# Shorter tail: late shared-expert outputs and leftover part adds reordered, quarter-height mask matmuls, earlier end padding

A Trainium2 kernel in raw Bass, reviewed for correctness before it was run.

## The reference

~~~python
import numpy as np
import jax
import jax.numpy as jnp
def _softmax(x, axis=-1):
    return jax.nn.softmax(x, axis=axis)
def _gelu(x):
    return jax.nn.gelu(x, approximate=True)
def _silu(x):
    return jax.nn.silu(x)
def _sigmoid(x):
    return jax.nn.sigmoid(x)
def _layernorm(x, axis=-1, eps=1e-05):
    m = jnp.mean(x, axis=axis, keepdims=True)
    v = jnp.var(x, axis=axis, keepdims=True)
    return (x - m) / jnp.sqrt(v + eps)
def _scatter_add(tgt, idx, src, axis=0):
    return tgt.at[idx].add(src)
def _segment_sum(src, seg, n):
    return jax.ops.segment_sum(src, seg, n)
kernel_name = 'mk_flamingo_gated_d1_seqx_r4_0a0707'
def setup_inputs(seed: int=0):
    np.random.seed(seed)
    _w = jnp.asarray
    def _rec_inputs():
        import jax
        import jax.numpy as jnp
        _rk = jax.random.key(seed)
        x = 7.22e-05 + 1 * jax.random.normal(jax.random.fold_in(_rk, 1), (4, 1024, 256), jnp.float32)
        _lenS = 1024 - jax.random.randint(jax.random.fold_in(_rk, 7), (4,), 0, max(1, 1024 // 4) + 1, jnp.int32)
        _lenS2 = 154 - jax.random.randint(jax.random.fold_in(_rk, 8), (4,), 0, max(1, 154 // 4) + 1, jnp.int32)
        _ctx_768P = jax.random.normal(jax.random.fold_in(_rk, 11), (4, 16, 192), jnp.float32)
        _ctx_768c = jax.random.dirichlet(jax.random.fold_in(_rk, 511), 0.3 * jnp.ones((16,), jnp.float32), (4, 154))
        _ctx_768t = jnp.einsum('bsk,bkd->bsd', _ctx_768c, _ctx_768P)
        _ctx_768t = _ctx_768t * jax.lax.rsqrt(jnp.mean(jnp.square(_ctx_768t)) + 1e-12) * 0.953939
        ctx_768 = -0.000191848 + 0.999787 * (_ctx_768t + 0.3 * jax.random.normal(jax.random.fold_in(_rk, 611), (4, 154, 192), jnp.float32))
        _validS = jnp.arange(1024)[None, :] < _lenS[:, None]
        _validS2 = jnp.arange(154)[None, :] < _lenS2[:, None]
        _causal = jnp.tril(jnp.ones((1024, 1024), dtype=bool))
        mask_BxS2_bk0 = jnp.logical_not(jnp.broadcast_to(_validS2[:, :], (4, 154)))
        _g = jax.random.normal(jax.random.fold_in(_rk, 9001), (2, 1), jnp.float32)
        _g = jnp.sign(_g) * jnp.maximum(jnp.abs(_g), 1.0) + (_g == 0) * 1.0
        g_xattn = _g[0]
        g_ffn = _g[1]
        return (x, ctx_768, mask_BxS2_bk0, g_xattn, g_ffn)
    x, ctx_768, mask_BxS2_bk0, g_xattn, g_ffn = _rec_inputs()
    def _L0_xattn_setup():
        import jax, jax.numpy as jnp
        import numpy as np
        HEADS = 8
        DIM_HEAD = 64
        QUERY_DIM = 256
        CONTEXT_DIM = 192
        INNER = HEADS * DIM_HEAD
        key = jax.random.key(seed)
        ks = jax.random.split(key, 8)
        b, n, j = (4, 512, 512)
        x = jax.random.normal(ks[0], (b, n, QUERY_DIM), dtype=jnp.float32)
        context = jax.random.normal(ks[1], (b, j, CONTEXT_DIM), dtype=jnp.float32)
        mask = jax.random.randint(ks[2], (b, j), 0, 2).astype(jnp.bool_)
        W_q = jax.random.normal(ks[3], (QUERY_DIM, INNER), dtype=jnp.float32) / np.sqrt(QUERY_DIM)
        W_k = jax.random.normal(ks[4], (CONTEXT_DIM, INNER), dtype=jnp.float32) / np.sqrt(CONTEXT_DIM)
        W_v = jax.random.normal(ks[5], (CONTEXT_DIM, INNER), dtype=jnp.float32) / np.sqrt(CONTEXT_DIM)
        W_o = jax.random.normal(ks[6], (INNER, QUERY_DIM), dtype=jnp.float32) / np.sqrt(INNER)
        b_o = jax.random.normal(ks[7], (QUERY_DIM,), dtype=jnp.float32) * 0.01
        return {'x': x, 'context': context, 'mask': mask, 'W_q': W_q, 'W_k': W_k, 'W_v': W_v, 'W_o': W_o, 'b_o': b_o}
    _L0_xattn_all = _L0_xattn_setup()
    _L0_xattn_in = {k: v for k, v in _L0_xattn_all.items() if k in ('W_q', 'W_k', 'W_v', 'W_o', 'b_o')}
    del _L0_xattn_all
    def _L0_ffn_setup():
        import jax, jax.numpy as jnp
        import numpy as np
        HIDDEN = 256
        MOE_INTER = 128
        SHARED_INTER = 512
        N_EXPERTS = 32
        TOP_K = 6
        N_GROUP = 8
        TOPK_GROUP = 4
        ROUTED_SCALE = 2.5
        def _relu2(x):
            return jnp.square(jax.nn.relu(x))
        def _router(x, gate_w, e_bias):
            T = x.shape[0]
            logits = x.astype(jnp.float32) @ gate_w.astype(jnp.float32).T
            scores = jax.nn.sigmoid(logits)
            sc = scores + e_bias[None, :]
            g = sc.reshape(T, N_GROUP, N_EXPERTS // N_GROUP)
            group_scores = jax.lax.top_k(g, 2)[0].sum(-1)
            group_idx = jax.lax.top_k(group_scores, TOPK_GROUP)[1]
            group_mask = jnp.zeros_like(group_scores).at[jnp.arange(T)[:, None], group_idx].set(1.0)
            score_mask = jnp.repeat(group_mask, N_EXPERTS // N_GROUP, axis=1)
            masked = jnp.where(score_mask > 0, sc, 0.0)
            topk_idx = jax.lax.stop_gradient(jax.lax.top_k(masked, TOP_K)[1])
            topk_w = jnp.take_along_axis(scores, topk_idx, axis=1)
            topk_w = topk_w / (topk_w.sum(-1, keepdims=True) + 1e-20)
            topk_w = topk_w * ROUTED_SCALE
            return (topk_idx, topk_w)
        if __name__ == '__main__':
            out = reference(**setup_inputs())
            print(out.shape, out.dtype)
        key = jax.random.key(seed)
        ks = jax.random.split(key, 6)
        s = 0.02
        return {'hidden_states': jax.random.normal(ks[0], (2, 256, HIDDEN), jnp.float32), 'gate_w': jax.random.normal(ks[1], (N_EXPERTS, HIDDEN), jnp.float32) * s, 'e_bias': jnp.zeros((N_EXPERTS,), jnp.float32), 'up_w': jax.random.normal(ks[2], (N_EXPERTS, MOE_INTER, HIDDEN), jnp.float32) * s, 'down_w': jax.random.normal(ks[3], (N_EXPERTS, HIDDEN, MOE_INTER), jnp.float32) * s, 'shared_up_w': jax.random.normal(ks[4], (SHARED_INTER, HIDDEN), jnp.float32) * s, 'shared_down_w': jax.random.normal(ks[5], (HIDDEN, SHARED_INTER), jnp.float32) * s}
    _L0_ffn_all = _L0_ffn_setup()
    _L0_ffn_in = {k: v for k, v in _L0_ffn_all.items() if k in ('gate_w', 'e_bias', 'up_w', 'down_w', 'shared_up_w', 'shared_down_w')}
    del _L0_ffn_all
    return {'x': x, 'ctx_768': ctx_768, 'mask_BxS2_bk0': mask_BxS2_bk0, 'g_xattn': g_xattn, 'g_ffn': g_ffn, 'L0_xattn_W_q': _L0_xattn_in['W_q'], 'L0_xattn_W_k': _L0_xattn_in['W_k'], 'L0_xattn_W_v': _L0_xattn_in['W_v'], 'L0_xattn_W_o': _L0_xattn_in['W_o'], 'L0_xattn_b_o': _L0_xattn_in['b_o'], 'L0_ffn_gate_w': _L0_ffn_in['gate_w'], 'L0_ffn_e_bias': _L0_ffn_in['e_bias'], 'L0_ffn_up_w': _L0_ffn_in['up_w'], 'L0_ffn_down_w': _L0_ffn_in['down_w'], 'L0_ffn_shared_up_w': _L0_ffn_in['shared_up_w'], 'L0_ffn_shared_down_w': _L0_ffn_in['shared_down_w']}
def reference(x, ctx_768, mask_BxS2_bk0, g_xattn, g_ffn, L0_xattn_W_q, L0_xattn_W_k, L0_xattn_W_v, L0_xattn_W_o, L0_xattn_b_o, L0_ffn_gate_w, L0_ffn_e_bias, L0_ffn_up_w, L0_ffn_down_w, L0_ffn_shared_up_w, L0_ffn_shared_down_w):
    import jax
    import jax.numpy as jnp
    def _L0_xattn_ref(x, context, mask, W_q, W_k, W_v, W_o, b_o):
        import jax, jax.numpy as jnp
        import numpy as np
        HEADS = 8
        DIM_HEAD = 64
        QUERY_DIM = 256
        CONTEXT_DIM = 192
        INNER = HEADS * DIM_HEAD
        b, n, _ = x.shape
        j = context.shape[1]
        scale = DIM_HEAD ** (-0.5)
        q = (x @ W_q).reshape(b, n, HEADS, DIM_HEAD)
        k = (context @ W_k).reshape(b, j, HEADS, DIM_HEAD)
        v = (context @ W_v).reshape(b, j, HEADS, DIM_HEAD)
        sim = jnp.einsum('bihd,bjhd->bhij', q, k) * scale
        max_neg = -jnp.finfo(sim.dtype).max
        sim = jnp.where(mask[:, None, None, :], sim, max_neg)
        attn = jax.nn.softmax(sim, axis=-1)
        out = jnp.einsum('bhij,bjhd->bihd', attn, v).reshape(b, n, INNER)
        return out @ W_o + b_o
    def _L0_ffn_ref(hidden_states, gate_w, e_bias, up_w, down_w, shared_up_w, shared_down_w):
        import jax, jax.numpy as jnp
        import numpy as np
        HIDDEN = 256
        MOE_INTER = 128
        SHARED_INTER = 512
        N_EXPERTS = 32
        TOP_K = 6
        N_GROUP = 8
        TOPK_GROUP = 4
        ROUTED_SCALE = 2.5
        def _relu2(x):
            return jnp.square(jax.nn.relu(x))
        def _router(x, gate_w, e_bias):
            T = x.shape[0]
            logits = x.astype(jnp.float32) @ gate_w.astype(jnp.float32).T
            scores = jax.nn.sigmoid(logits)
            sc = scores + e_bias[None, :]
            g = sc.reshape(T, N_GROUP, N_EXPERTS // N_GROUP)
            group_scores = jax.lax.top_k(g, 2)[0].sum(-1)
            group_idx = jax.lax.top_k(group_scores, TOPK_GROUP)[1]
            group_mask = jnp.zeros_like(group_scores).at[jnp.arange(T)[:, None], group_idx].set(1.0)
            score_mask = jnp.repeat(group_mask, N_EXPERTS // N_GROUP, axis=1)
            masked = jnp.where(score_mask > 0, sc, 0.0)
            topk_idx = jax.lax.stop_gradient(jax.lax.top_k(masked, TOP_K)[1])
            topk_w = jnp.take_along_axis(scores, topk_idx, axis=1)
            topk_w = topk_w / (topk_w.sum(-1, keepdims=True) + 1e-20)
            topk_w = topk_w * ROUTED_SCALE
            return (topk_idx, topk_w)
        if __name__ == '__main__':
            out = reference(**setup_inputs())
            print(out.shape, out.dtype)
        B, S, H = hidden_states.shape
        x = hidden_states.reshape(-1, H)
        T = x.shape[0]
        topk_idx, topk_w = _router(x, gate_w, e_bias)
        combine = jnp.zeros((T, N_EXPERTS), topk_w.dtype).at[jnp.arange(T)[:, None], topk_idx].add(topk_w)
        h = _relu2(jnp.einsum('th,eih->tei', x, up_w))
        h = h * combine[:, :, None]
        moe_out = jnp.einsum('tei,ehi->th', h, down_w)
        shared = _relu2(x @ shared_up_w.T) @ shared_down_w.T
        return (moe_out + shared).reshape(B, S, H)
    x = x + jnp.tanh(g_xattn[0]) * _L0_xattn_ref(_layernorm(x, axis=-1), ctx_768, mask_BxS2_bk0, L0_xattn_W_q, L0_xattn_W_k, L0_xattn_W_v, L0_xattn_W_o, L0_xattn_b_o)
    x = x + jnp.tanh(g_ffn[0]) * _L0_ffn_ref(_layernorm(x, axis=-1), L0_ffn_gate_w, L0_ffn_e_bias, L0_ffn_up_w, L0_ffn_down_w, L0_ffn_shared_up_w, L0_ffn_shared_down_w)
    return x
_drawn_inputs = setup_inputs
def setup_inputs(seed=0):
    import zlib
    import numpy as np
    out = dict(_drawn_inputs(seed))
    spreads = {'L0_ffn_e_bias': (0.0, 0.374)}
    factors = {'L0_xattn_b_o': 8.0, 'L0_ffn_gate_w': 3.297, 'L0_ffn_up_w': 2.71}
    for name, (base, spread) in spreads.items():
        noise = np.random.default_rng([zlib.crc32(name.encode()), seed]).standard_normal(out[name].shape)
        drawn = base * np.exp(spread * noise) if base else spread * noise
        out[name] = jnp.asarray(drawn.astype(out[name].dtype))
    for name, factor in factors.items():
        out[name] = (out[name] * factor).astype(out[name].dtype)
    return out
~~~

## The kernel before

This version passed the check below.

Parts that the change does not touch are left out, as marked.

~~~python
from contextlib import ExitStack
import concourse.bass as bass
from concourse import mybir
F32 = mybir.dt.float32
BF16 = mybir.dt.bfloat16
I32 = mybir.dt.int32
U32 = mybir.dt.uint32
U8 = mybir.dt.uint8
ALU = mybir.AluOpType
ACT = mybir.ActivationFunctionType
AX_X = mybir.AxisListType.X
P = 128
EPS = 1e-5
BIG = 3.0e38
MASKED = 2.0 ** 100
RSQRT_MAGIC = 1597463007.0
ROUTED_SCALE = 2.5
N_TOK, D = 4096, 256
NB, J = 4, 154
NH, DH, INNER = 8, 64, 512
KC, MC = D // P, INNER // P
NE, NG, GE, TOPG, TOPK = 32, 8, 4, 4, 6
NT = N_TOK // P
TB = 4
NBLK = NT // TB
JP = 160
NCH = NH * JP // P
N_WIN = 8
BANK_H = (3, 2, 3)
BANK_0 = (0, 3, 5)
HALVES = ((0, 4), (1, 5), (2, 6), (3, 7))
REGION = N_TOK + P
N_TILES = 224
N_PAIRS = N_TILES // 2
DUMMY = NE * REGION
WIN = P + J + P
V_SIZE = N_WIN * P
V_AT = NT * D
K_AT = V_AT + NB * V_SIZE
PROB_AT = K_AT + MC * NB * J
Q_AT = PROB_AT + NCH * P
ATT_AT = Q_AT + MC * P
TAIL = NE * 512
RING_BANKS = (0, 1, 2, 3, 4, 5, 7)
FIRST_Q = 11
HEAD_ORDER = ((0, 0), (1, 1), (0, 1), (1, 2), (2, 2), (3, 3), (2, 3), (3, 4), (4, 5), (5, 6), (4, 6), (5, 7), (6, 7),
              (7, 8), (6, 8), (7, 9))
C_EYE, C_IOTA, C_BASE, C_TRI, C_CUM, C_TILE, C_EXP, C_SEG, C_PAD, C_DST = 0, 128, 160, 192, 320, 448, 672, 673, 674, 675
C_UP = C_DST + TB * TOPK
PAUSE = 320
R_ID, R_W, R_TO, R_BASE, ROW = D, D + TOPK, D + 2 * TOPK, D + 3 * TOPK, D + 3 * TOPK + 2
GAP, FULL = 5, 3
DVE_NORM = tuple(t for t in range(10, NT) if t % 4 in (2, 3))
ACT_NORM = tuple(t for t in range(10, NT) if t % 4 in (0, 1))
ROW_0 = DUMMY - TOPK * N_TOK
EARLY, EARLY_PAIRS, XT_EARLY = 8, 8, 6
SEG_END = (EARLY, EARLY, 12, 16, 20, 24, 28, 30, 31, NT)
NSEG = len(SEG_END)
NTAB = -(-NSEG // 4)
C_ALL = C_UP + 4 * NTAB
TABLES = [(4 * a, min(4, NSEG - 4 * a) * NE) for a in range(NTAB)]
DONE = [-(-((TOPK * P * t + NE * (P - 1)) // P) // 2) for t in SEG_END[:-1]]
assert (TOPK * P * EARLY - NE * (P - 1)) // P >= 2 * EARLY_PAIRS
PART_READY = {0: DONE[1], 8: DONE[2], 12: DONE[3], 16: DONE[4], 20: DONE[5], 24: DONE[6]}
PART_LOAD = {DONE[1] + 5 + 12 * t // 5: t for t in range(24)}
PART_LOAD.update({DONE[6] + 5 + 2 * i: 24 + i for i in range(4)})
STORED = sum(p + 13 < N_PAIRS for p in PART_LOAD)
N_EARLY, N_LAST = len(PART_LOAD), NT - SEG_END[6]
ROWS_T, UP, DOWN = 1, 3, 5
LATE = [(i, s) for i in range(FULL, NBLK) for s in range(8) if i >= GAP or s >= 4][:-TB]
SHARED_STEP = {1 + 27 * k // 7: task for k, task in enumerate(LATE)}
def flamingo_block(nc, x, x_t, ctx_t, mask, g_xattn, g_ffn, w_q, w_k, w_v, w_o, b_o, gate_t, e_bias,
                   w_sh, w_moe, consts, out):
    x_tiles = x.rearrange("(t p) d -> p t d", p=P)
    out_tiles = out.rearrange("(t p) d -> t p d", p=P)
    rows = nc.dram_tensor("routed_rows", [DUMMY + NE * P + P, ROW], F32, kind="Internal").ap()
    parts = nc.dram_tensor("token_parts", [TOPK * N_TOK + N_TILES * P, D], F32, kind="Internal").ap()
    part_tiles = parts[0:TOPK * N_TOK, :].rearrange("(t p k) d -> t p (k d)", p=P, k=TOPK)
    with ExitStack() as ctx:
        def sb(name, shape, dt):
            return ctx.enter_context(nc.sbuf_tensor(name, shape, dt))
        def sem(name):
            return ctx.enter_context(nc.semaphore(name))
        ps = ctx.enter_context(nc.psum_tensor("ps", [P, 8, 512], F32))
        x_all = sb("x_all", [P, NT, D], F32)
        big = sb("big", [P, TAIL + 4 * TB * P + TB * ROW + 432], F32)
        xt_in = big[:, 0:V_AT].rearrange("p (t c n) -> p t c n", t=NT, c=KC)
        v_all = [big[:, V_AT + b * V_SIZE:V_AT + (b + 1) * V_SIZE] for b in range(NB)]
# ... lines 89 to 111 left out
        st2 = sb("st2", [P, 6], F32)
        mask_bf = sb("mask_bf", [P, NB, J], BF16)
        mv2 = sb("mv2", [P, 2 * TB, 2], F32)
        rstd2 = sb("rstd2", [P, TB], F32)
# ... lines 116 to 246 left out
        s_dn2 = sem("late_shared_out_psum")
        s_acc2 = sem("late_shared_added")
        s_lg = sem("logits_psum")
        s_le = sem("logits_exp")
# ... lines 251 to 279 left out
        def normed_blk(b):
            return norm_sets[b % 3 if b < NBLK - 1 else 3]
        def normed(t):
            return normed_blk(t // TB)[:, t % TB, :]
        def x2t_bank(b, j):
            return 5 if j == 0 else 6 if b < NBLK - 1 else 4
        def xt(p):
            return xt_early[p % 2] if p < XT_EARLY else xt_late[:, p % 2, :]
        block = ctx.enter_context(nc.Block())
        def map_groups():
# ... lines 290 to 296 left out
        def saved(eng, g):
            return (g + 2) // 2 if eng == 0 else (g + 1) // 2
        @block.sync
        def _(sp):
# ... lines 301 to 308 left out
            load_x_t(0)
            sp.dma_start(wo, w_o).then_inc(s_wo, 16)
            for i in range(1, 4):
                load_x(i)
                load_x_t(i)
            sp.wait_ge(s_ready, 1)
            sp.dma_start(rows[DUMMY:DUMMY + NE * P, :].rearrange("(t p) d -> p t d", p=P),
                         pad_row[:].unsqueeze(1).broadcast_to([P, NE, ROW])).then_inc(s_zf, 16)
            sp.dma_start(w_shared[:], w_sh).then_inc(s_sh, 16)
            for i in range(2):
                sp.wait_ge(s_hq, NT // 2 * (i + 1))
                sp.dma_start(w_exp[:, 8 * i:8 * i + 8, :], w_moe[:, 8 * i:8 * i + 8, :]).then_inc(s_we[i], 16)
            sp.wait_ge(s_av, NT)
            sp.dma_start(w_exp[:, 16:NE, :], w_moe[:, 16:NE, :]).then_inc(s_we[2], 16)
            sp.wait_ge(s_end, 1)
            regs = [[sp.alloc_register(f"sp_row_{i}_{j}") for j in range(4)] for i in range(4)]
            def pad_ends(q):
                sp.load(regs[q % 4], end_i[0:1, 4 * q:4 * q + 4])
                for j in range(4):
                    at = sp.snap(regs[q % 4][j], min_val=0, max_val=DUMMY)
                    sp.dma_start(rows[bass.ds(at, P), :], pad_row[:]).then_inc(s_zf, 16)
            for q in range(4):
                pad_ends(q)
            for i in range(EARLY // TB):
                sp.wait_ge(s_sca[i], 16 * 24)
            sp.wait_ge(s_row, 1)
            sp.wait_ge(s_up, 4 * 4)
            def load_rows(p):
                if p % 2 == 0:
                    sp.load(regs[p // 2 % 4], row_i[0:1, 2 * p:2 * p + 4])
                if p >= 6:
                    sp.wait_ge(s_step, ROWS_T + p - 6)
                    sp.wait_ge(s_pick, (p - 6) // 2 + 1)
                for j in range(2):
                    at = sp.snap(regs[p // 2 % 4][p % 2 * 2 + j], min_val=0, max_val=DUMMY + NE * P)
                    sp.dma_start(ring[:, p % 6, j, :], rows[bass.ds(at, P), :]).then_inc(s_ld[p % 6], 16)
            def store(t):
                sp.wait_ge(s_fin, t + 1)
                sp.dma_start(out_tiles[t], x_all[:, t, :]).then_inc(s_st, 16)
            for p in range(N_PAIRS):
                if p == 2048 // (2 * ROW):
                    sp.wait_ge(s_up, 4 * 5)
                if p == 6:
                    for q in range(4, NE // 4):
                        pad_ends(q)
                if p == EARLY_PAIRS:
                    for i in range(3):
                        sp.wait_ge(s_sca[i], 16 * 24 * len(range(i, NBLK, 3)))
                    sp.wait_ge(s_zf, 16 * (NE + 1))
                load_rows(p)
                if p - 13 in PART_LOAD:
                    store(PART_LOAD[p - 13])
            sp.wait_ge(s_step, DOWN + N_PAIRS - 1)
            for i in range(N_LAST):
                t = NT - N_LAST + i
                if t in SEG_END:
                    done = DONE[SEG_END.index(t) + 1] if t < SEG_END[-2] else N_PAIRS
                    for j in range(8):
                        sp.wait_ge(s_ys[j], 32 * -(-(done - j) // 8))
                sp.dma_start(sums[:, i, :, :].rearrange("p k d -> p (k d)"), part_tiles[NT - N_LAST + i]).then_inc(s_pl2[i], 16)
            for t in range(STORED, NT - N_LAST):
                store(t)
            sp.wait_ge(s_st, 16 * NT)
        @block.gpsimd
        def _(pool):
# ... lines 374 to 392 left out
            def normalise(T):
                pool.wait_ge(s_rs, T + 1)
                p3 = prob[T % 3].rearrange("p (h j) -> p h j", h=NH)[:, :, 0:J]
                nc.gpsimd.tensor_tensor(p3, p3, rsum[:, T % 2, :].unsqueeze(2).broadcast_to([P, NH, J]),
                                        ALU.mult).then_inc(s_pn, 1)
            paused = [0]
            def pause():
                if paused[0]:
                    pool.wait_ge(s_pause, paused[0])
                else:
                    pool.wait_ge(s_xb, NT)
                paused[0] += 1
                nc.gpsimd.memset(bias_o[:].bitcast(BF16)[:, 0:PAUSE], 0.0).then_inc(s_pause, 1)
            def scatter(i):
                t, k = i // TOPK, i % TOPK
                if t % TB == 0 and k == 0:
                    pool.wait_ge(s_slot, t // TB + 1)
                nc.gpsimd.indirect_dma_start(
                    rows, bass.IndirectOffsetOnAxis(ap=slots[:, t, k:k + 1], axis=0), normed(t), None
                ).then_inc(s_sca[t // TB % 3], 16)
            def slot_step(T, k):
                if k == 0:
                    pool.wait_ge(s_hq, T + 2)
                elif k == 1 and T < NT:
                    pool.wait_ge(s_sc, T + 1)
                elif k == 2:
# ... lines 419 to 438 left out
            bound = pool.to_reg(TOPK * N_TOK - 1)
            for p in range(N_PAIRS):
                pool.wait_ge(s_ey[p % 2], p // 2 + 1)
                pool.wait_ge(s_step, min(DOWN + p + 2, N_PAIRS + 4))
                for j in range(2):
                    nc.gpsimd.indirect_dma_start(
                        parts, bass.IndirectOffsetOnAxis(ap=place[:, p // 2 % 8, p % 2 * 2 + j:p % 2 * 2 + j + 1], axis=0),
                        y_sb[p % 8][:, j * D:(j + 1) * D], None,
                        bounds_check=bound, oob_is_err=False).then_inc(s_ys[p % 8], 16)
        @block.scalar
        def _(act):
            A = nc.scalar
# ... lines 451 to 459 left out
            act.dma_start(gate_w[:], gate_t).then_inc(s_const, 16)
            act.dma_start(mask_u8, mask.rearrange("b j -> (b j)").partition_broadcast(P)).then_inc(s_mrow, 16)
            act.wait_ge(s_const, 16 * 6)
            A.activation(tanh_g[:], gates[:], ACT.Tanh).then_inc(s_tanh, 1)
# ... lines 464 to 467 left out
            for g, (kind, b, n) in enumerate(groups):
# ... lines 469 to 477 left out
                if kind == "k":
                    A.activation(k_all[:, n, 2 * b * J:2 * (b + 1) * J], ps[:, bank, 0:2 * J], ACT.Copy,
                                 scale=DH ** -0.5).then_inc(s_ma, 1)
                else:
                    A.activation(v_all[b][:, 512 * n:512 * n + 512], ps[:, bank, :], ACT.Copy).then_inc(s_ma, 1)
# ... lines 483 to 516 left out
            def hidden_late(i, s):
                act.wait_ge(s_up, 4 * i + s + 1)
                if s == 0:
                    act.wait_ge(s_dn2, 4 * (i - FULL))
                h = h_late[:, s, :]
                A.activation(h, ps[:, 4, :], ACT.Relu).then_inc(s_relu, 1)
# ... lines 523 to 535 left out
            for T in range(NT + 3):
# ... lines 537 to 558 left out
                if T - 1 in ACT_NORM:
                    normalise(T - 1)
                if T % 4 == 3 and T >= 7:
                    logits_exp((T - 7) // 4)
            act.wait_ge(s_av, NT)
# ... lines 564 to 609 left out
            for p in range(2):
                save_rows_t(p)
                copy_up(p)
            for p in range(N_PAIRS + 2):
                if p + 2 < N_PAIRS:
                    save_rows_t(p + 2)
                    copy_up(p + 2)
                if p >= 2 and p % 2 == 0:
                    save_out(p - 2)
                if p in SHARED_STEP and SHARED_STEP[p][1] < 4:
                    hidden_late(*SHARED_STEP[p])
                if p in PART_LOAD:
                    load_parts(PART_LOAD[p])
            for t in range(NT - N_LAST, NT):
                act.wait_ge(s_fin, t + 1)
                act.dma_start(out_tiles[t], x_all[:, t, :]).then_inc(s_st, 16)
        @block.vector
        def _(dve):
            V = nc.vector
            def newton(var, y, a, half, tmp):
                V.tensor_scalar(a, var, EPS, None, ALU.add)
                V.tensor_scalar(half, var, EPS, -0.5, ALU.add, ALU.mult)
                dve.drain()
                V.tensor_scalar(tmp.bitcast(I32), a.bitcast(I32), 1, None, ALU.logical_shift_right)
                dve.drain()
                V.tensor_scalar(y.bitcast(I32), tmp.bitcast(I32), -1.0, RSQRT_MAGIC, ALU.mult, ALU.add)
                dve.drain()
                for _ in range(3):
                    V.tensor_tensor(a, y, y, ALU.mult)
                    dve.drain()
                    V.tensor_tensor(a, a, half, ALU.mult)
                    dve.drain()
                    V.scalar_tensor_tensor(y, a, 1.5, y, ALU.add, ALU.mult)
                    dve.drain()
            dve.wait_ge(s_const, 16 * 6)
            dve.wait_ge(s_tanh, 1)
            dve.wait_ge(s_mrow, 16)
            V.tensor_scalar(mask_bf[:].rearrange("p b j -> p (b j)"), mask_u8, -1.0, MASKED / DH, ALU.add, ALU.mult).then_inc(s_mask, 1)
            V.tensor_copy(tri_bf[:], cst[:, C_TRI:C_TRI + P])
            V.tensor_scalar(bias_o[:], bias_o[:], tanh_g[:, 0:1], None, ALU.mult)
            dve.wait_ge(s_clr, 1)
            V.memset(pad_row[:, R_BASE:R_BASE + 1], 1.0).then_inc(s_ready, 1)
            def stats(t):
                dve.wait_ge(s_x[t // 8], 16)
                for i in range(2):
                    ins = V.bn_stats(st1[:, t % 4 + i, :], x_all[:, t + i, :])
                ins.then_inc(s_var, 1)
                dve.drain()
                for i in range(2):
                    V.bn_aggr(mv1[:, t + i, :], st1[:, t % 4 + i, :])
            def norm_in_scale(a, b):
                dve.drain()
                n = slice(a, b)
                newton(mv1[:, n, 1], rstd1[:, n], nwt[:, 0, n], nwt[:, 1, n], nwt[:, 2, n])
            for g, (kind, b, n) in enumerate(groups):
                if g % 2 == 0:
                    continue
                bank = RING_BANKS[g % 7]
                dve.wait_ge(s_mp, g + 1)
                if kind == "k":
                    V.tensor_scalar(k_all[:, n, 2 * b * J:2 * (b + 1) * J], ps[:, bank, 0:2 * J], DH ** -0.5, None,
                                    ALU.mult).then_inc(s_mv, 1)
                else:
                    V.tensor_copy(v_all[b][:, 512 * n:512 * n + 512], ps[:, bank, :]).then_inc(s_mv, 1)
                if g == 3:
# ... lines 675 to 685 left out
            def maxima(T, q):
                if q == 0:
                    dve.wait_ge(s_sc, T + 1)
                h, n = BANK_0[q], BANK_H[q]
                V.tensor_reduce(nmax[:, T % 2, h:h + n], ps[:, q, 0:n * J].rearrange("p (a j) -> p a j", a=n),
                                op=ALU.max, axis=AX_X, negate=True)
            def scale_maxima(T, a, b):
                dve.drain()
# ... lines 694 to 697 left out
            def normalise(T):
                p3 = prob[T % 3].rearrange("p (h j) -> p h j", h=NH)[:, :, 0:J]
                V.tensor_tensor(p3, p3, rsum[:, T % 2, :].unsqueeze(2).broadcast_to([P, NH, J]), ALU.mult).then_inc(s_pnv, 1)
            def residual_add(T):
                dve.wait_ge(s_av, T + 1)
# ... lines 703 to 709 left out
            def norm_out(b):
# ... lines 711 to 752 left out
                for i in range(TB):
                    T = TB * b + i
                    V.tensor_scalar(normed(T)[:, 0:D], x_all[:, T, :], mv[:, i, 0:1], rstd2[:, i:i + 1],
                                    ALU.subtract, ALU.mult).then_inc(s_xn2, 1)
            def add_shared(i, h):
                dve.wait_ge(s_dn, 2 * i + h + 1)
                x2 = x_all[:, TB * i + 2 * h:TB * i + 2 * h + 2, :].rearrange("p t d -> p (t d)")
                V.scalar_tensor_tensor(x2, ps[:, 6 + h, :], tanh_g[:, 1:2], x2, ALU.mult, ALU.add).then_inc(s_acc, 1)
            def add_late(t):
                dve.wait_ge(s_dn2, t - TB * FULL + 1)
                V.scalar_tensor_tensor(x_all[:, t, :], ps[:, 5, t % 2 * D:(t % 2 + 1) * D], tanh_g[:, 1:2], x_all[:, t, :],
                                       ALU.mult, ALU.add).then_inc(s_acc2, 1)
            first, other, low, chosen = [grp[:, i, :, :] for i in range(4)]
            def router_scores(b):
# ... lines 767 to 811 left out
            def router_slots(b):
                dve.wait_ge(s_rk, b + 1)
                V.tensor_tensor(key[:], ps[:, 5, 0:P].rearrange("p (t e) -> p t e", t=TB),
                                base_e.unsqueeze(1).broadcast_to([P, TB, NE]), ALU.add).then_inc(s_rkr, 1)
                V.tensor_reduce(run_d[:], sel[:].rearrange("p t e -> p e t"), op=ALU.add, axis=AX_X)
                if TB * b + 2 in SEG_END:
# ... lines 818 to 924 left out
            for a, (_, n) in enumerate(TABLES):
                V.tensor_scalar(skip_m[0:n, a * P:(a + 1) * P], skip[0:n, a:a + 1].broadcast_to([n, P]), float(P),
                                cst[0:n, C_SEG:C_SEG + 1], ALU.mult, ALU.add)
                V.tensor_scalar(inside[0:n, a, 0:N_TILES], cst[0:n, C_TILE:C_TILE + N_TILES], excl[0:n, a:a + 1], None, ALU.is_ge)
# ... lines 929 to 939 left out
            def pick_rows(q):
# ... lines 941 to 944 left out
                r = ring[:, 2 * q % 6:2 * q % 6 + 2, :, :].rearrange("p a j d -> p (a j) d")
                V.tensor_tensor(is_e[:], r[:, :, R_ID:R_ID + TOPK], tile_key[:, 4 * q:4 * q + 4].unsqueeze(2).broadcast_to([P, 4, TOPK]),
                                ALU.is_equal)
                V.tensor_tensor(to_spill[:], r[:, :, R_BASE], spill[:, 4 * q:4 * q + 4], ALU.mult)
                dve.drain()
                V.tensor_tensor(pick[:], r[:, :, R_W:R_W + 2 * TOPK].rearrange("p a (c k) -> p a c k", c=2),
                                is_e[:].unsqueeze(2).broadcast_to([P, 4, 2, TOPK]), ALU.mult)
                dve.drain()
                V.tensor_reduce(pair_w[:, q % 8, :, :], pick[:], op=ALU.add, axis=AX_X)
# ... lines 954 to 961 left out
            def save_out(p):
# ... lines 963 to 968 left out
                V.tensor_tensor(y_sb[p % 8].rearrange("p (j d) -> p j d", j=2),
                                ps[:, 7, :].rearrange("p (j d) -> p j d", j=2),
                                w.unsqueeze(2).broadcast_to([P, 2, D]), ALU.mult).then_inc(s_ey[1], 1)
            def add_parts(t, step):
                g = parts_sb[t % 3]
                if step == 0:
                    dve.wait_ge(s_pl[t % 3], 16 * (t // 3 + 1))
                    V.tensor_tensor(g[:, 0:3, :], g[:, 0:3, :], g[:, 3:6, :], ALU.add)
                elif step == 1:
                    V.tensor_tensor(g[:, 0, :], g[:, 0, :], g[:, 1, :], ALU.add)
                    V.tensor_tensor(x_all[:, t, :], x_all[:, t, :], g[:, 2, :], ALU.add)
                else:
                    V.tensor_tensor(x_all[:, t, :], x_all[:, t, :], g[:, 0, :], ALU.add).then_inc(s_fin, 1)
            for p in range(N_PAIRS + 2):
                if p < N_PAIRS:
                    relu_square(p)
                if p >= 3 and p % 2:
                    save_out(p - 2)
                if p % 2 == 0 and p < N_PAIRS:
                    pick_rows(p // 2)
                if p in SHARED_STEP and SHARED_STEP[p][1] >= 4:
                    add_late(TB * SHARED_STEP[p][0] + SHARED_STEP[p][1] - 4)
                for step in (2, 1, 0):
                    if p - 3 - step in PART_LOAD:
                        add_parts(PART_LOAD[p - 3 - step], step)
                        dve.drain()
            for p, t in PART_LOAD.items():
                for step in range(3):
                    if p + 3 + step > N_PAIRS + 1:
                        add_parts(t, step)
                        dve.drain()
            for t in range(NT - TB, NT):
                add_late(t)
            dve.drain()
            for t in range(NT - N_LAST, NT):
                g = sums[:, t - NT + N_LAST, :, :]
                dve.wait_ge(s_pl2[t - NT + N_LAST], 16)
                V.tensor_tensor(g[:, 0, :], g[:, 0, :], g[:, 1, :], ALU.add)
                dve.drain()
                V.tensor_tensor(x_all[:, t, :], x_all[:, t, :], g[:, 0, :], ALU.add)
                dve.drain()
                dve.wait_ge(s_pp, t - NT + N_LAST + 1)
                V.tensor_tensor(x_all[:, t, :], ps[:, t % 4, 0:D], x_all[:, t, :], ALU.add).then_inc(s_fin, 1)
        @block.tensor
        def _(pe):
            M = nc.tensor.matmul
            pe.wait_ge(s_clr, 1)
            pe.wait_ge(s_wk, 16)
            def queries(T):
                if T % 8 == 0:
                    pe.wait_ge(s_xt[T // 8], 16)
                if T >= 1:
                    pe.wait_ge(s_q, T)
                if T >= 9 and T % TB == 1:
                    pe.wait_ge(s_x2t, 2 * ((T - 9) // TB) + 2)
                for m in range(MC):
                    for c in range(KC):
                        ins = M(ps[:, 6, m * P:(m + 1) * P], wq[:, c, m * P:(m + 1) * P], xt_in[:, T, c, :],
                                start=c == 0, stop=c == KC - 1, skip_group_check=True)
                return ins
            for g, (kind, b, n) in enumerate(groups):
# ... lines 1030 to 1032 left out
                if kind == "k":
                    if n == 0:
                        pe.wait_ge(s_ctx[b], 32)
                    for c in range(2):
                        ins = M(ps[:, bank, 0:2 * J], wk[:, c, n * P:(n + 1) * P], ctx_w[:, c, 2 * b:2 * b + 2, P:P + J],
                                start=c == 0, stop=c == 1)
                else:
                    if b == 0 and n == 0:
                        pe.wait_ge(s_wv, 16)
                    for w in range(4 * n, 4 * n + 4):
                        h, ch = w // 2, (w + 1) // 2
                        win = P + ch * P - h * JP
                        for c in range(2):
                            ins = M(ps[:, bank, w % 4 * P:(w % 4 + 1) * P], ctx_w[:, c, b, win:win + P],
                                    wv[:, c, :].rearrange("p (g n) -> p g n", g=2)[:, :, h * DH:(h + 1) * DH],
                                    start=c == 0, stop=c == 1, skip_group_check=True)
                ins.then_inc(s_mp, 1)
                if g == FIRST_Q - 2:
                    pe.wait_ge(s_wq, 16)
                    for c in range(KC):
                        ins = M(ps[:, 6, :], mean_w, wq[:, c, :], start=c == 0, stop=c == KC - 1)
                    ins.then_inc(s_wm, 1)
                if g == FIRST_Q + 2:
                    pe.wait_ge(s_wc, 1)
                    queries(0).then_inc(s_hq, 1)
            queries(1).then_inc(s_hq, 1)
            pe.wait_ge(s_ma, saved(0, len(groups) - 1))
            pe.wait_ge(s_mv, saved(1, len(groups) - 1))
            pe.wait_ge(s_mask, 1)
            def bank_free(T, q):
                if T >= 1:
                    pe.wait_ge(s_exp, 3 * T - 2 + q)
            def mask_row(b, q):
                r = slice(0, DH) if q == 0 else slice(DH, 2 * DH)
                return M(ps[:, q, 0:BANK_H[q] * J].rearrange("p (h j) -> p h j", j=J), ones_bf[r, :],
                         mask_bf[r, b:b + 1, :].broadcast_to([DH, BANK_H[q], J]), start=True, stop=False,
                         skip_group_check=True)
            def head(T, m, half):
                b = T // (NT // NB)
                h = HALVES[m][half]
                q = 0 if h < BANK_0[1] else 1 if h < BANK_0[2] else 2
                r = slice(half * DH, (half + 1) * DH)
                at = (h - BANK_0[q]) * J
                return M(ps[:, q, at:at + J], q_t[T % 2][r, m, :], k_all[r, m, b * J:(b + 1) * J], start=False, stop=True,
                         skip_group_check=True)
            def scores(T):
                b = T // (NT // NB)
                pe.wait_ge(s_q, T + 1)
                bank_free(T, 1)
                mask_row(b, 1)
                bank_free(T, 2)
                mask_row(b, 0)
                mask_row(b, 2)
                head(T, 0, 0)
                head(T, 0, 1).then_inc(s_half, 1)
                for m in (1, 2):
                    head(T, m, 0)
# ... lines 1090 to 1093 left out
            def probs_t(T, g):
                if g == 0:
                    if T in DVE_NORM:
                        pe.wait_ge(s_pnv, DVE_NORM.index(T) + 1)
                    elif T in ACT_NORM:
                        pe.wait_ge(s_pna, ACT_NORM.index(T) + 1)
                    else:
                        pe.wait_ge(s_pn, T + 1)
                    if T >= 1:
# ... lines 1103 to 1110 left out
            def heads_out(T):
# ... lines 1112 to 1114 left out
                for i, (h, c) in enumerate(HEAD_ORDER):
                    if i in (0, 7, 13):
                        pe.wait_ge(s_pt, 3 * T + (0, 7, 13).index(i) + 1)
                    at = (h % 4 + c % 5) * P + h // 4 * DH
                    ins = M(ps[h % 2 * DH:(h % 2 + 1) * DH, 7, h // 2 * P:(h // 2 + 1) * P], v_all[b][:, at:at + DH],
                            prob_t[:, c * P:(c + 1) * P], start=c * P <= h * JP, stop=(c + 1) * P >= h * JP + J,
                            skip_group_check=True)
                ins.then_inc(s_hq, 1)
            def attn_out(T):
# ... lines 1124 to 1126 left out
                for m in range(MC):
                    ins = M(ps[:, 7, 0:D], att_t[:, m * P:(m + 1) * P], wo[:, m, :], start=m == 0, stop=m == MC - 1,
                            skip_group_check=True)
                ins.then_inc(s_av, 1)
            def normed_2_t(b, j):
                pe.wait_ge(s_xn2, TB * b + 2 * j + 2)
                if j == 1 and b < NBLK - 1:
                    pe.wait_ge(s_q, min(TB * b + 9, NT))
                elif j == 1:
# ... lines 1136 to 1138 left out
                for i in range(2):
                    T = TB * b + 2 * j + i
# ... lines 1141 to 1145 left out
            def logits(b):
                pe.wait_ge(s_x2t, 2 * b + 2)
                for c in range(KC):
                    for i in range(TB):
                        ins = M(ps[i * NE:(i + 1) * NE, 5, 0:P], gate_w[:, c, :], x2t[b][:, c, i * P:(i + 1) * P],
                                start=c == 0, stop=c == KC - 1, skip_group_check=True)
                ins.then_inc(s_lg, 1)
            def logits_t(b):
                pe.wait_ge(s_le, b + 1)
                nc.tensor.transpose(ps[:, 5, 0:P], exp_t[:], ident).then_inc(s_lt, 1)
            def ranks(b):
# ... lines 1157 to 1159 left out
                o = ps[:, 5, 0:P].rearrange("p (t e) -> p t e", t=TB)
                M(o, tri_bf[:], sel[:], start=True, stop=False, skip_group_check=True)
                M(o, ones_bf[:], live.unsqueeze(1).broadcast_to([P, TB, NE]), start=False, stop=False, skip_group_check=True)
                for i in range(TB - 1):
                    ins = M(o[:, i + 1:TB, :], ones_bf[:], sel[:, i:i + 1, :].broadcast_to([P, TB - 1 - i, NE]),
                            start=False, stop=i == TB - 2, skip_group_check=True)
                ins.then_inc(s_rk, 1)
            def up(i, s):
                if i == 0 and s == 0:
                    pe.wait_ge(s_sh, 16)
                    pe.wait_ge(s_exp, 3 * NT)
                if i == 0 and s == 3:
                    pe.wait_ge(s_pt, 3 * NT)
                if s == 0:
# ... lines 1174 to 1179 left out
            def down(i, h):
                if h == 0:
                    pe.wait_ge(s_h, 4 * i + 4)
                if i == 0:
                    pe.wait_ge((s_q, s_x1)[h], NT)
                else:
                    pe.wait_ge(s_acc, 2 * i - 1 + h)
                for t in (2 * h, 2 * h + 1):
                    for s in range(4):
                        ins = M(ps[:, 6 + h, t % 2 * D:(t % 2 + 1) * D], h_shared[i][:, s, t * P:(t + 1) * P], down_sh[:, s, :],
                                start=s == 0, stop=s == 3, skip_group_check=True)
                ins.then_inc(s_dn, 1)
            def up_late(i, s):
                if s == 0:
                    pe.wait_ge(s_x2t, 2 * i + 2)
                pe.wait_ge(s_relu, 4 * i + s)
                for c in range(KC):
                    ins = M(ps[:, 4, :], up_sh[:, c, s, :], x2t[i][:, c, :], start=c == 0, stop=c == KC - 1)
                ins.then_inc(s_up, 1)
            def down_late(t):
                if t % TB == 0:
                    pe.wait_ge(s_h, t + TB)
                if t > TB * FULL:
                    pe.wait_ge(s_acc2, t - TB * FULL)
                h = h_odd if t // TB == FULL else h_late
                for s in range(4):
                    ins = M(ps[:, 5, t % 2 * D:(t % 2 + 1) * D], h[:, s, t % TB * P:(t % TB + 1) * P], down_sh[:, s, :],
                            start=s == 0, stop=s == 3, skip_group_check=True)
                ins.then_inc(s_dn2, 1)
            for T in range(NT + 3):
                if T < NT:
                    scores(T)
                elif T == NT + 1:
                    for s in range(3):
                        up(0, s)
                elif T == NT + 2:
                    up(0, 3)
                if 2 <= T < NT + 2:
                    probs_t(T - 2, 0)
                if T % 4 == 3 and T >= 7:
                    normed_2_t((T - 7) // 4, 0)
                    normed_2_t((T - 7) // 4, 1)
                if T >= 3:
                    attn_out(T - 3)
                if T % 4 == 1 and T >= 9:
                    ranks((T - 9) // 4)
                if 2 <= T < NT + 2:
                    probs_t(T - 2, 1)
                    probs_t(T - 2, 2)
                if T + 2 < NT:
                    ins = queries(T + 2)
                    if T < 2:
                        ins.then_inc(s_hq, 1)
                if T % 4 == 3 and T >= 7:
                    logits((T - 7) // 4)
                if 2 <= T < NT + 2:
                    heads_out(T - 2)
                if T % 4 == 3 and T >= 7:
                    logits_t((T - 7) // 4)
            for s in range(4):
# ... lines 1240 to 1255 left out
            for a, (s, n) in enumerate(TABLES):
                for i in range(2):
                    at = 2 * (i * NTAB + a)
                    M(ps[0:n, 4, at:at + 2], run[:, (s + 1 - i) * NE:(s + 1 - i) * NE + n], ones_bf[:, 0:2], start=True, stop=True,
                      skip_group_check=True)
            M(ps[:, 4, 32:32 + NE], ones_bf[:], live, start=True, stop=True, skip_group_check=True).then_inc(s_cnt, 1)
            down(2, 1)
            pe.wait_ge(s_til, 1)
            for a, (_, n) in enumerate(TABLES):
                at = 64 + 2 * a
                for i in range(a):
                    M(ps[0:n, 4, at:at + 2], ones_bf[:, 0:n], tiles_bf[:, i, :], start=i == 0, stop=False, skip_group_check=True)
                ins = M(ps[0:n, 4, at:at + 2], cst[0:n, C_CUM:C_CUM + n], tiles_f[0:n, a, :], start=a == 0, stop=True,
                        skip_group_check=True)
            ins.then_inc(s_cum, 1)
            up(3, 0)
            up(3, 1)
            for a, (_, n) in enumerate(TABLES):
                pe.wait_ge(s_pst, a + 1)
                M(ps[:, 5, 0:N_TILES], skip_m[0:n, a * P:(a + 1) * P], inside[0:n, a, 0:N_TILES], start=a == 0,
                  stop=a == NTAB - 1, skip_group_check=True)
            for a, (_, n) in enumerate(TABLES):
                ins = M(ps[0:2, 5, 256:256 + N_TILES], cst[0:n, C_EXP:C_EXP + 2], inside[0:n, a, 0:N_TILES], start=a == 0,
                        stop=a == NTAB - 1, skip_group_check=True)
            ins.then_inc(s_tab, 1)
            up(3, 2)
# ... lines 1282 to 1308 left out
            def expert_down(p):
# ... lines 1310 to 1312 left out
                if p < 2:
                    pe.wait_ge(s_acc, 2 * FULL - 1 + p)
                else:
                    pe.wait_ge(s_ey[p % 2], p // 2)
# ... lines 1317 to 1345 left out
_INS = ["x", "x_t", "ctx_t", "mask", "g_xattn", "g_ffn", "w_q", "w_k", "w_v", "w_o", "b_o", "gate_t", "e_bias",
        "w_sh", "w_moe", "consts"]
def kernel(x, ctx_768, mask_BxS2_bk0, g_xattn, g_ffn, L0_xattn_W_q, L0_xattn_W_k, L0_xattn_W_v, L0_xattn_W_o,
# ... lines 1349 to 1399 left out
    for name in _INS:
        a = np.ascontiguousarray(arrays[name])
        feeds[f"in_{name}"] = a
        args.append(nc.dram_tensor(f"in_{name}", a.shape, mybir.dt.from_np(a.dtype), kind="ExternalInput").ap())
    out = nc.dram_tensor("out", arrays["x"].shape, F32, kind="ExternalOutput").ap()
# ... lines 1405 to 1408 left out
~~~

## The change

The change trims idle time in the scores loop and in the kernel's tail. The mask is added to the scores by matmuls over 32 rows on three separate row groups, with the mask constant rescaled to match. The late shared-expert down projection alternates between two halves of its PSUM bank with a looser wait. The vector engine mixes the last late adds with the leftover part adds. The sync engine writes six groups of end padding before the row loads instead of four.

~~~diff
--- before.py
+++ after.py
@@ -63,8 +63,9 @@
 assert (TOPK * P * EARLY - NE * (P - 1)) // P >= 2 * EARLY_PAIRS
 PART_READY = {0: DONE[1], 8: DONE[2], 12: DONE[3], 16: DONE[4], 20: DONE[5], 24: DONE[6]}
 PART_LOAD = {DONE[1] + 5 + 12 * t // 5: t for t in range(24)}
 PART_LOAD.update({DONE[6] + 5 + 2 * i: 24 + i for i in range(4)})
+LEFT = [(t, step) for p, t in PART_LOAD.items() for step in range(3) if p + 3 + step > N_PAIRS + 1]
 STORED = sum(p + 13 < N_PAIRS for p in PART_LOAD)
 N_EARLY, N_LAST = len(PART_LOAD), NT - SEG_END[6]
 ROWS_T, UP, DOWN = 1, 3, 5
 LATE = [(i, s) for i in range(FULL, NBLK) for s in range(8) if i >= GAP or s >= 4][:-TB]
@@ -326,9 +327,9 @@
                 sp.load(regs[q % 4], end_i[0:1, 4 * q:4 * q + 4])
                 for j in range(4):
                     at = sp.snap(regs[q % 4][j], min_val=0, max_val=DUMMY)
                     sp.dma_start(rows[bass.ds(at, P), :], pad_row[:]).then_inc(s_zf, 16)
-            for q in range(4):
+            for q in range(6):
                 pad_ends(q)
             for i in range(EARLY // TB):
                 sp.wait_ge(s_sca[i], 16 * 24)
             sp.wait_ge(s_row, 1)
@@ -348,9 +349,9 @@
             for p in range(N_PAIRS):
                 if p == 2048 // (2 * ROW):
                     sp.wait_ge(s_up, 4 * 5)
                 if p == 6:
-                    for q in range(4, NE // 4):
+                    for q in range(6, NE // 4):
                         pad_ends(q)
                 if p == EARLY_PAIRS:
                     for i in range(3):
                         sp.wait_ge(s_sca[i], 16 * 24 * len(range(i, NBLK, 3)))
@@ -643,9 +644,9 @@
                     dve.drain()
             dve.wait_ge(s_const, 16 * 6)
             dve.wait_ge(s_tanh, 1)
             dve.wait_ge(s_mrow, 16)
-            V.tensor_scalar(mask_bf[:].rearrange("p b j -> p (b j)"), mask_u8, -1.0, MASKED / DH, ALU.add, ALU.mult).then_inc(s_mask, 1)
+            V.tensor_scalar(mask_bf[:].rearrange("p b j -> p (b j)"), mask_u8, -1.0, MASKED / 32, ALU.add, ALU.mult).then_inc(s_mask, 1)
             V.tensor_copy(tri_bf[:], cst[:, C_TRI:C_TRI + P])
             V.tensor_scalar(bias_o[:], bias_o[:], tanh_g[:, 0:1], None, ALU.mult)
             dve.wait_ge(s_clr, 1)
             V.memset(pad_row[:, R_BASE:R_BASE + 1], 1.0).then_inc(s_ready, 1)
@@ -991,15 +992,17 @@
                 for step in (2, 1, 0):
                     if p - 3 - step in PART_LOAD:
                         add_parts(PART_LOAD[p - 3 - step], step)
                         dve.drain()
-            for p, t in PART_LOAD.items():
-                for step in range(3):
-                    if p + 3 + step > N_PAIRS + 1:
-                        add_parts(t, step)
-                        dve.drain()
-            for t in range(NT - TB, NT):
-                add_late(t)
+            late = [t for t, step in LEFT if step == 0]
+            add_late(NT - TB)
+            for t, step in LEFT:
+                add_parts(t, step)
+                dve.drain()
+                if step == 2 and t == late[0]:
+                    add_late(NT - TB + 1)
+            add_late(NT - TB + 2)
+            add_late(NT - TB + 3)
             dve.drain()
             for t in range(NT - N_LAST, NT):
                 g = sums[:, t - NT + N_LAST, :, :]
                 dve.wait_ge(s_pl2[t - NT + N_LAST], 16)
@@ -1062,11 +1065,11 @@
             def bank_free(T, q):
                 if T >= 1:
                     pe.wait_ge(s_exp, 3 * T - 2 + q)
             def mask_row(b, q):
-                r = slice(0, DH) if q == 0 else slice(DH, 2 * DH)
+                r = (slice(0, 32), slice(64, 96), slice(96, 128))[q]
                 return M(ps[:, q, 0:BANK_H[q] * J].rearrange("p (h j) -> p h j", j=J), ones_bf[r, :],
-                         mask_bf[r, b:b + 1, :].broadcast_to([DH, BANK_H[q], J]), start=True, stop=False,
+                         mask_bf[r, b:b + 1, :].broadcast_to([32, BANK_H[q], J]), start=True, stop=False,
                          skip_group_check=True)
             def head(T, m, half):
                 b = T // (NT // NB)
                 h = HALVES[m][half]
@@ -1198,10 +1201,10 @@
                 ins.then_inc(s_up, 1)
             def down_late(t):
                 if t % TB == 0:
                     pe.wait_ge(s_h, t + TB)
-                if t > TB * FULL:
-                    pe.wait_ge(s_acc2, t - TB * FULL)
+                if t >= TB * FULL + 2:
+                    pe.wait_ge(s_acc2, t - TB * FULL - 1)
                 h = h_odd if t // TB == FULL else h_late
                 for s in range(4):
                     ins = M(ps[:, 5, t % 2 * D:(t % 2 + 1) * D], h[:, s, t % TB * P:(t % TB + 1) * P], down_sh[:, s, :],
                             start=s == 0, stop=s == 3, skip_group_check=True)
~~~

## The check

The check is the build for the chip, then a run in the instruction-level simulator with its race detector on. The run must end, and the outputs must be finite and agree with the reference within bounds. The ways it can end:

A. it passes
B. a data race: two accesses to the same memory (SBUF, PSUM or DRAM) that nothing orders, a PSUM bank conflict among them
C. a semaphore race: a wait that different increments can meet, or an increment or clear that is not ordered with a wait and can change what the wait sees
D. deadlock or hang: instructions wait on each other for ever, whether the build finds the cycle, the simulator stops, or the run times out
E. NaN or inf turns up in an output or on the way
F. wrong values: finite, but they differ from the reference by more than the check allows
G. a read of memory that was never written or still holds another tile's data, or an access out of bounds
H. the build refuses the kernel: no space, an operand or instruction that the hardware rules do not allow, or a check of the builder such as low-precision accumulation
I. the chip stops the program with an error

## The review, before the run

**Late shared output, PSUM bank 5 (riskiest).** `down_late(t)` writes `ps[:, 5, t % 2 * D:(t % 2 + 1) * D]` on all 128 partitions. `add_late(t)` reads that half on the vector engine.
- Before, `down_late(t)` waited for `s_acc2 >= t - TB * FULL`, so `add_late(t-1)` had finished and the bank had one user at a time.
- Now it waits for `t - TB * FULL - 1`, so only `add_late(t-2)` has finished. That protects the columns being overwritten, but not the bank.
- A half is 256 fp32, and two halves are the 512 fp32 of one 2 KiB bank. The Trainium skill's PSUM page says a TensorE write and a VectorE access to one bank and quadrant collide even at disjoint columns, and that the guard must be by bank.

Tail, with `TB * FULL` = 12:
- `down_late(29)` needs `s_acc2 >= 16`, met by `add_late(12..27)`. `add_late(28)` needs `s_dn2 >= 17`, met by `down_late(28)`. Neither waits for the other.
- `down_late(31)` needs `s_acc2 >= 18`, which is `add_late(29)`. `add_late(30)` needs `s_dn2 >= 19`, which `down_late(30)` can meet while the vector engine does the leftover adds. When `add_late(29)` ends, PE starts writing half 1 while the vector engine reads half 0 in the next instruction. No shown line orders the pair, and they should overlap in time.

Inside the pair loop the late tasks are three or four pairs apart, so other waits probably order most of them. The visible rest of the kernel keeps PSUM apart by bank: `down(i, h)` has a bank per `h`, `bank_free` waits per bank, and the final sums use `t % 4` banks. The data itself would survive `start=True`, which clears written-bits but not finished sums.

**Counts.** `s_acc2` rises once per `add_late`, in order 12..31, so the threshold for t-2 is exact. `s_zf` still totals 1 + 24 + 8 = 33 DMAs, matching `16 * (NE + 1)`.

**Deadlock.** `DONE` is 40, 40, 52, 64, 76, 88, 100, 106, 109, so the last `PART_LOAD` keys are 105, 107, 109 and 111. `LEFT` is (26,2), (27,0), (27,1), (27,2), and `late[0]` is 27. The vector order is `add_late(28)`, these four steps, then 29, 30 and 31. PE issues 28 and 29 without needing the new adds. 30 needs add 28, and 31 needs add 29. There is no cycle in the code shown.

**Leftover adds.** Each `add_parts` step keeps its `dve.drain()`. `add_late` touches `x_all` tiles 28 to 31 and the leftovers touch 26 and 27. The drain before the final sums remains.

**Mask values.** Each masked entry is -2^95, exact in bf16, and 32 rows sum to -2^100, as 64 rows of -2^94 did. A fully masked batch still gives equal scores, hence a uniform softmax.

**Mask operands.** Both operands start at 0, 64 or 96 with 32 rows. The skill's TensorE page gives 96 as a legal row tile. Bank 0 takes rows 0–31 then heads on 0–63; banks 1 and 2 take 64–95 and 96–127, then heads on 64–127 first. Each mask therefore shares a row group with the next matmul of its bank. `start=True` still covers the full head width on all partitions. A builder limit on base partition 96 is a small risk.

**Padding.** `pad_ends(4)` and `pad_ends(5)` reuse `regs[0]` and `regs[1]` in SP program order. `end_i` is read after `s_end`, as before. The pads lie beyond each expert's rows, apart from scatters and from the full early tiles. Groups 6 and 7 use `regs[2]` and `regs[3]` before `load_rows(6)` reloads `regs[3]`.

Least trust: `if t >= TB * FULL + 2: pe.wait_ge(s_acc2, t - TB * FULL - 1)`.

A 0.27, B 0.61, C 0.01, D 0.02, E 0.01, F 0.02, G 0.01, H 0.04, I 0.01

Forecast: B

## The result

The version failed with a data race.

~~~text
PsumBankConflict: PSUM bank conflict (core 0): DVE READ(ps) and the earlier PE WRITE(ps) both use PSUM bank 5, partitions 0-31, and nothing orders them: the earlier instruction is PE instruction #3149 and engine DVE is only synchronized with PE instructions through #3145. Two engines may not access one 2048-byte PSUM bank within the same 32-partition quadrant at the same time, reads included and whether or not their bytes overlap (here partitions 0-127 on PE and 0-127 on DVE): the bank is one single-ported RAM per partition and the hardware does not arbitrate. On trn2 the NEFF runs to completion and NRT reports TRAINIUM_NC_ERROR_TYPE_PSUM_COLLISION (NRT_EXEC_COMPLETED_WITH_ERR, code 1004), a colliding read can return corrupted data and a colliding Activation or DVE write is mostly dropped; measured for every pairing of a PE write, an Activation read or write and a DVE read or write in one block, clean across quadrants and across banks. Order the two with a semaphore wait, or put them on different banks. (neuron-cc's scheduler fences such pairs, in a pass concourse does not run; Tile serializes the accesses to each PSUM bank.)
Prior Instruction I-17139 :  PE Matmult out=[dt.float32@ps_set+2816:[[4096, 128], [1, 256]]] in=[dt.float32@w_shared_set+1792:[[2048, 128], [1, 256]], dt.float32@hid_set+3712:[[4096, 128], [1, 128]]] start_tensor_calc=False stop_tensor_calc=True tile_size=(128, 128) tile_position=(0, 0)  update:S[late_shared_out_psum]++1
Current Instruction I-10505 : DVE TensorScalarPtr wait:S[late_shared_out_psum]>=17 out=[dt.float32@x_all_set+7168:[[8192, 128], [1, 256]]] in=[dt.float32@ps_set+2560:[[4096, 128], [1, 256]], dt.float32@tanh_g_set+1:[[2, 128], [1, 1]], dt.float32@x_all_set+7168:[[8192, 128], [1, 256]]] op0=AluOpType.mult reverse0=False op1=AluOpType.add reverse1=False apply_transpose=False is_tensor_scalar_addr=False is_scalar_tensor_tensor=True is_tensor_tensor_scan=False negate_second_output=False  update:S[late_shared_added]++1
~~~

## The repair

A later version passed the same check. Against the failing version:

~~~diff
--- before.py
+++ after.py
@@ -278,18 +278,20 @@
         s_fin = sem("tile_finished")
         s_st = sem("output_stored")
         norm_sets = [x_n2[:, 0:TB, :], x_n2[:, TB:2 * TB, :], x_n2b, x_n2c]
         def normed_blk(b):
             return norm_sets[b % 3 if b < NBLK - 1 else 3]
         def normed(t):
             return normed_blk(t // TB)[:, t % TB, :]
         def x2t_bank(b, j):
             return 5 if j == 0 else 6 if b < NBLK - 1 else 4
+        def down_bank(t):
+            return 4 if t >= NT - TB and t % 2 else 5
         def xt(p):
             return xt_early[p % 2] if p < XT_EARLY else xt_late[:, p % 2, :]
         block = ctx.enter_context(nc.Block())
         def map_groups():
             for b in range(0, NB, 2):
                 for m in range(MC):
                     yield "k", b // 2, m
                 for i in range(2):
                     for n in range(2):
@@ -755,19 +757,19 @@
                     T = TB * b + i
                     V.tensor_scalar(normed(T)[:, 0:D], x_all[:, T, :], mv[:, i, 0:1], rstd2[:, i:i + 1],
                                     ALU.subtract, ALU.mult).then_inc(s_xn2, 1)
             def add_shared(i, h):
                 dve.wait_ge(s_dn, 2 * i + h + 1)
                 x2 = x_all[:, TB * i + 2 * h:TB * i + 2 * h + 2, :].rearrange("p t d -> p (t d)")
                 V.scalar_tensor_tensor(x2, ps[:, 6 + h, :], tanh_g[:, 1:2], x2, ALU.mult, ALU.add).then_inc(s_acc, 1)
             def add_late(t):
                 dve.wait_ge(s_dn2, t - TB * FULL + 1)
-                V.scalar_tensor_tensor(x_all[:, t, :], ps[:, 5, t % 2 * D:(t % 2 + 1) * D], tanh_g[:, 1:2], x_all[:, t, :],
+                V.scalar_tensor_tensor(x_all[:, t, :], ps[:, down_bank(t), t % 2 * D:(t % 2 + 1) * D], tanh_g[:, 1:2], x_all[:, t, :],
                                        ALU.mult, ALU.add).then_inc(s_acc2, 1)
             first, other, low, chosen = [grp[:, i, :, :] for i in range(4)]
             def router_scores(b):
                 dve.wait_ge(s_lt, b + 1)
                 V.tensor_scalar(score[:].rearrange("p t e -> p (t e)"), ps[:, 5, 0:P], 1.0, None, ALU.add)
                 dve.drain()
                 V.reciprocal(score[:], score[:])
                 dve.drain()
                 V.tensor_tensor(biased[:], score[:], bias_e[:].unsqueeze(1).broadcast_to([P, TB, NE]), ALU.add)
@@ -1196,23 +1198,25 @@
                 if s == 0:
                     pe.wait_ge(s_x2t, 2 * i + 2)
                 pe.wait_ge(s_relu, 4 * i + s)
                 for c in range(KC):
                     ins = M(ps[:, 4, :], up_sh[:, c, s, :], x2t[i][:, c, :], start=c == 0, stop=c == KC - 1)
                 ins.then_inc(s_up, 1)
             def down_late(t):
                 if t % TB == 0:
                     pe.wait_ge(s_h, t + TB)
-                if t >= TB * FULL + 2:
+                if t > NT - TB:
                     pe.wait_ge(s_acc2, t - TB * FULL - 1)
+                elif t > TB * FULL:
+                    pe.wait_ge(s_acc2, t - TB * FULL)
                 h = h_odd if t // TB == FULL else h_late
                 for s in range(4):
-                    ins = M(ps[:, 5, t % 2 * D:(t % 2 + 1) * D], h[:, s, t % TB * P:(t % TB + 1) * P], down_sh[:, s, :],
+                    ins = M(ps[:, down_bank(t), t % 2 * D:(t % 2 + 1) * D], h[:, s, t % TB * P:(t % TB + 1) * P], down_sh[:, s, :],
                             start=s == 0, stop=s == 3, skip_group_check=True)
                 ins.then_inc(s_dn2, 1)
             for T in range(NT + 3):
                 if T < NT:
                     scores(T)
                 elif T == NT + 1:
                     for s in range(3):
                         up(0, s)
                 elif T == NT + 2:
~~~

## Which parts matter

Each of these was run through the same check:

- only the part of the repair at lines 287 to 287 (from `def xt(p):`) of the failing version: failed with a data race, as before
- the repair without its part at lines 764 to 764 (from `V.scalar_tensor_tensor(x_all[:, t, :], ps[:, 5, t % 2 * D:(t % 2 + 1) `) of the failing version: failed with a data race, as before
- the repair without its part at lines 1205 to 1209 (from `if t >= TB * FULL + 2:`) of the failing version: failed with a data race, as before

## Why

The fault is the loosened wait in `down_late`, combined with two half-bank buffers that share one PSUM bank.

```
if t >= TB * FULL + 2:
    pe.wait_ge(s_acc2, t - TB * FULL - 1)
```

`TB * FULL` is 12, and `add_late(t)` raises `s_acc2` once per tile from 12 upward. A threshold of t-13 therefore proves only that `add_late(t-2)` has finished. The older threshold, t-12, proved `add_late(t-1)`. Tile t-2 last used the columns that `down_late(t)` overwrites. Tile t-1 is still in the other 256 columns of bank 5.

The message can be tied to a trip.
- The vector instruction waits for `late_shared_out_psum` at 17. Since `add_late` waits for t - 12 + 1, t is 28. Its output offset 7168 is 28 × 256, and its PSUM offset 2560 is 5 × 512, the first half of bank 5.
- The PE instruction writes offset 2816, the second half. Each `down_late` issues four matmuls. The vector engine is synchronized through #3145 and the conflicting write is #3149, four later. That makes it the last matmul of `down_late(29)`.
- `down_late(29)` needed `s_acc2` at 16, which `add_late(27)` had already met. `add_late(28)` needed only `down_late(28)`. Neither waits for the other, so PE and the vector engine could use the bank together.

The repair adds `down_bank(t)`, which sends tiles 29 and 31 to bank 4 and leaves 28 and 30 in bank 5. The writer and the reader both use it. For the last three tiles the loose wait stays, now safely. `down_late(30)` waits for `add_late(28)` and `down_late(31)` waits for `add_late(29)`, each the previous user of its bank. Neighbouring tiles from 28 on are in different banks. For tiles 13 to 28 the repair restores the old wait on tile t-1. This cures the fault: every same-bank pair here is ordered, and pairs that may overlap are in different banks.

The runs of parts agree.
- The helper alone changes nothing that executes, and the race remains.
- Without the reader's change, `add_late(29)` would read bank 5 while `down_late(30)`, which waits only for `add_late(28)`, may write it. That run failed with a race.
- Without lines 1205 to 1209, PE still writes bank 5 under the loose wait, so the 28 and 29 pair remains. That run also failed.

Lines 1205 to 1209 hold both the wait and the matmul destination, so no run separates the two. Restoring only the old condition and threshold in the failing version would be a smaller repair, at the cost of the overlap in the tail (not run). `down_late(13)` to `down_late(28)` raised no report without the strict wait (tile 13 had no `s_acc2` wait at all in the failing version). The stop at `add_late(28)` against `down_late(29)` suggests that other waits ordered them.

The mask rows, the padding groups and the reordered leftover adds are unchanged by the repair, and the repaired version passed. They did not have to change for the failure to go away.

## On a chip

It would do harm on a chip if the two accesses overlapped in time: by the Trainium skill's PSUM page, a TensorE write and a VectorE read of one bank and quadrant raise a collision error at status 1004 even at disjoint columns, and the colliding read mostly returns wrong data. Those wrong sums would go into `x_all` and from there into the output. How often the two would overlap in this kernel on a chip is not shown.

## The review in hindsight

The review was right, and it named the line and the pair. The deciding step set the new threshold against the bank size: "That protects the columns being overwritten, but not the bank." It then counted the waits for tiles 28 and 29 and concluded "Neither waits for the other", which is the pair in the message.

Its timing argument was for tiles 30 and 31, while the report came from 28 and 29; both pairs follow from the same loosened wait. It also wrote "The data itself would survive `start=True`". That is right about `start=True`, which clears written-bits and not data; it does not speak of what a colliding read returns, which is the harm described above.

The remark that other waits "probably order most" of the pair loop's tasks was left open. The run stopping only at tile 28 fits it but does not prove it.

## What to carry to other kernels

When a wait is loosened so that two halves of a PSUM buffer can alternate, check whether the halves lie in one 2 KiB bank. Disjoint columns are not enough: a matmul into one half and another engine's read of the other half on the same 32-partition quadrant must be ordered or put in separate banks. Work out which earlier consumer the new threshold proves finished, then list every access to that bank that may still be running. If the overlap is wanted, move both the writer and the reader of alternate tiles to a second bank, and check what else uses that bank and whether it has finished. Here the runs that left either the writer or the reader on the old bank failed.
